# A change to a kernel

A Trainium2 kernel in raw Bass. Each change is traced through the code before it is run; then its result is given, and at the end why.

## The inputs

From the reference program:

~~~python
kernel_name = 'mk_perceiver_d2_seqx_r8_3d9806'
~~~

The reference program's inputs, by name, type and shape:

~~~text
x: float32 [32, 32, 128]
ctx_1024: float32 [32, 257, 128]
L0_attn_Wk: float32 [128, 128]
L0_attn_Wv: float32 [128, 128]
L0_attn_Wr: float32 [128, 128]
L0_attn_Wo: float32 [128, 128]
L0_attn_time_decay: float32 [128]
L0_attn_time_first: float32 [128]
L0_attn_time_mix_key: float32 [128]
L0_attn_time_mix_value: float32 [128]
L0_attn_time_mix_receptance: float32 [128]
L0_ffn_shared_up: float32 [512, 128]
L0_ffn_shared_gate: float32 [512, 128]
L0_ffn_shared_down: float32 [128, 512]
L0_ffn_routed_up: float32 [7, 512, 128]
L0_ffn_routed_gate: float32 [7, 512, 128]
L0_ffn_routed_down: float32 [7, 128, 512]
L0_ffn_router_w: float32 [7, 128]
L1_xattn_w1: float32 [128, 512]
L1_xattn_b1: float32 [512]
L1_xattn_w2: float32 [512, 128]
L1_xattn_b2: float32 [128]
L1_xattn_g1: float32 [128]
L1_xattn_beta1: float32 [128]
L1_xattn_g2: float32 [128]
L1_xattn_beta2: float32 [128]
L1_xattn_g3: float32 [128]
L1_xattn_beta3: float32 [128]
L1_attn_Wq: float32 [128, 128]
L1_attn_bq: float32 [128]
L1_attn_Wk: float32 [128, 128]
L1_attn_bk: float32 [128]
L1_attn_Wv: float32 [128, 128]
L1_attn_bv: float32 [128]
L1_attn_Wo: float32 [128, 128]
L1_attn_bo: float32 [128]
L1_attn_Whel: float32 [16, 64, 8]
L1_attn_bhel: float32 [16, 64]
L1_ffn_gate: float32 [128, 16]
L1_ffn_W1: float32 [16, 128, 256]
L1_ffn_b1: float32 [16, 256]
L1_ffn_W2: float32 [16, 256, 128]
L1_ffn_b2: float32 [16, 128]
~~~

## The kernel

This version passes the check below. Parts that the changes do not touch are left out, as marked.

~~~python
import math
from contextlib import ExitStack
import concourse.bass as bass
from concourse import mybir
F32 = mybir.dt.float32
F32R = mybir.dt.float32r
BF16 = mybir.dt.bfloat16
I32 = mybir.dt.int32
ALU = mybir.AluOpType
ACT = mybir.ActivationFunctionType
AX = mybir.AxisListType
P = 128
NSEQ, T, D = 32, 32, 128
NT = NSEQ * T // P
HT = NT // 2
HN = HT * P
SPT = P // T
SPH = SPT * HT
S = 257
EPS = 1e-5
NE0, FF0, TOP0 = 8, 512, 2
NE1, FF1, TOP1 = 16, 256, 3
FFD = 512
NH, HD, HP = 16, 8, 32
NEG = -1e38
# ... lines 26 to 46 left out
def build(nc, d):
    with ExitStack() as ctx:
        def sb(name, shape, dt=F32):
            return ctx.enter_context(nc.sbuf_tensor(name, shape, dt))
        def sem(name):
            return ctx.enter_context(nc.semaphore(name))
        turn = [ctx.enter_context(nc.psum_tensor(f"turn{k}", [P, 512], F32)) for k in range(2)]
        pair = [ctx.enter_context(nc.psum_tensor(f"pair{k}", [P, 2, 512], F32)) for k in range(3)]
        bank = [turn[k][:, :] for k in range(2)] + [pair[k][:, j, :] for k in range(3) for j in range(2)]
        vec = sb("vec", [P, VEC_W])
        mat = sb("mat", [P, MAT_W])
        row = sb("row", [P, ROW_W])
        con = sb("con", [P, CON_W])
        selb = sb("selb", [P, NE0 + 1 + NE1], BF16)
        mb2 = sb("mb2", [3 * NE1, D])
        identb = sb("identb", [P, P], BF16)
        zerob = sb("zerob", [P, P], BF16)
        cq, ck = sb("cq", [P, 1]), sb("ck", [P, 1])
        X = sb("X", [P, NT, D])
        Y = sb("Y", [P, NT, D])
        Y2b = sb("Y2b", [P, NT * D + 8])
        Y2 = Y2b[:, 0:NT * D].rearrange("p (t h) -> p t h", t=NT)
        YT = sb("YT", [P, NT * P])
        st = sb("st", [P, NT, 6])
        mv = sb("mv", [P, NT, 2])
        ve, ry, rt = sb("ve", [P, NT]), sb("ry", [P, NT]), sb("rt", [P, NT])
        nmx, ssum = sb("nmx", [P, NT]), sb("ssum", [P, NT])
        omt, tdn, step_bias = sb("omt", [P, 3]), sb("tdn", [P, 1]), sb("step_bias", [P, 2])
        hstat, lntiny = sb("hstat", [P, 48]), sb("lntiny", [P, 1])
        hc = sb("hc", [P, 28])
        eps = sb("eps", [P, 1])
        with nc.sbuf_tensor("arena", [P, NSEQ * (S + 2 * D)], F32) as arena:
            pass
# ... lines 80 to 92 stand in the diff
        wh = [sb(f"wh{k}", [P, W0C], F32R) for k in range(2)]
        wl = [sb(f"wl{k}", [P, W0C], F32R) for k in range(2)]
        xch = [sb(f"xch{k}", [P, HN], F32R) for k in range(2)]
        xcl = [sb(f"xcl{k}", [P, HN], F32R) for k in range(2)]
        ph = [sb(f"ph{k}", [P, HN], F32R) for k in range(2)]
        pl = [sb(f"pl{k}", [P, HN], F32R) for k in range(2)]
        def slot(k, n=1):
            return work[:, k * HN:(k + n) * HN]
# ... lines 101 to 105 left out
        def rcol(name):
            return row[:, ROW_AT[name][0]:ROW_AT[name][0] + D]
        def ccol(name):
            return con[:, CON_AT[name][0]:CON_AT[name][0] + CON_AT[name][1]]
        def half(buf, h):
            return buf[:, h * HT:(h + 1) * HT, :].rearrange("p t h -> p (t h)")
        def yt(h):
            return YT[:, h * HN:(h + 1) * HN]
        def blk(ap, i):
            return ap[:, i * P:(i + 1) * P]
# ... lines 116 to 122 stand in the diff
        later = lambda v: v.rearrange("p (b t) -> p b t", t=T)[:, :, 1:T]
        first = lambda v: v.rearrange("p (b t) -> p b t", t=T)[:, :, 0:1]
        run = [work[:, 17 * HN:18 * HN + 1], Y2b[:, 0:HN + 1], Y2b[:, HN + 2:2 * HN + 3]]
        rw = lambda h: rexp(h, 0)
# ... lines 127 to 133 stand in the diff
        aslot = lambda k: arena[:, k * HN:(k + 1) * HN]
        rot = lambda n: aslot(n % 8)
        dot_q, dot_k = (lambda u: aslot(8 + u % 3)), (lambda u, k: aslot(11 + 3 * k + u % 3))
        rslot = lambda k: arena_r[:, k * HN:(k + 1) * HN]
# ... lines 138 to 149 left out
        vb_at = [Y2b[:, 0:HN], wraw[:, 0:HN], arena[:, 30 * HN:31 * HN], arena[:, 31 * HN:32 * HN],
                 Y2b[:, HN:2 * HN], wraw[:, HN:2 * HN], wraw[:, 2 * HN:3 * HN], slot(17)]
# ... lines 152 to 156 left out
        HEL_HI = 11
# ... lines 158 to 161 left out
        first_pair = arena[:, 26 * HN:28 * HN]
        def parts_of(w):
            return gpart[:, 0:NT * 3 * w].rearrange("p (t n) -> p t n", t=NT)
# ... lines 165 to 170 stand in the diff
        tok_ready = sem("tok_ready")
        tr_done = sem("tr_done")
        feat_ready = sem("feat_ready")
# ... lines 174 to 185 stand in the diff
        f_h, f_relu, f_out, f_sum = (sem("f_" + n) for n in ("h", "relu", "out", "sum"))
        h_w, h_zero, h_mask, strips_loaded, qk_loaded = (sem(n) for n in ("h_w", "h_zero", "h_mask", "strips_loaded", "qk_loaded"))
        h_hel, h_sq, h_n2, h_inv, h_norm, h_d, h_dq, h_hk, h_qs, h_dk, h_v, h_vb = (
            sem("h_" + n) for n in ("hel", "sq", "n2", "inv", "norm", "d", "dq", "hk", "qs", "dk", "v", "vb"))
        h_s, h_sxa, h_sxd, h_sub, h_exp, h_sum, h_et, h_ets, h_pv, h_o, h_out, h_x = (
            sem("h_" + n) for n in ("s", "sxa", "sxd", "sub", "exp", "sum", "et", "ets", "pv", "o", "out", "x"))
        moe = [{n: sem(f"moe{k}_{n}") for n in (
            "wload", "whi", "wsplit", "gbc", "xcm", "xch", "xcp", "gate", "mm", "act", "mul", "hi", "prod", "down",
            "copied", "back", "x")} for k in range(2)]
        stored = sem("stored")
# ... lines 196 to 204 left out
        SUMMED = [[len(s) * (n - 1) + at + 1 + free["down"] for at in last]
                  for s, n, last, free in ((STEPS0, NE0 // 2, LAST0, FREE0), (STEPS1, NE1 // 4, LAST1, FREE1))]
        WC = FF0
        WCH0, WCH1 = W0C // WC, W1C // WC
        ph4 = [b[:, 0:HN] for b in ph] + [b[:, W1C:W1C + HN] for b in wh]
        pl4 = [b[:, 0:HN] for b in pl] + [b[:, W1C:W1C + HN] for b in wl]
# ... lines 211 to 218 left out
        block = ctx.enter_context(nc.Block())
        @block.sync
        def _(sp):
# ... lines 222 to 231 stand in the diff
            sp.dma_start(wraw[:, :], d["w0"][0]).then_inc(moe[0]["wload"], 16)
            a, w = MAT_AT["Whel"]
            sp.dma_start(mat[:, n:a], d["mat"][:, n:a]).then_inc(par_loaded, 16)
            sp.dma_start(mat[:, a + w:MAT_W], d["mat"][:, a + w:MAT_W]).then_inc(par_loaded, 16)
            sp.dma_start(row[:, :], d["row"].to_broadcast([P, ROW_W])).then_inc(par_loaded, 16)
            sp.dma_start(mb2[:, :], d["mb2"]).then_inc(par_loaded, 16)
            sp.wait_ge(h_zero, 1)
            blocks = lambda v: v.rearrange("p (b x) -> p b x", x=P)
            raw, bias = blocks(d["mat"][:, a:a + w]), blocks(d["hbias"])
            for s in range(4):
                for rep in range(3):
                    r = T * s + HD * rep
                    sp.dma_start(hc[r:r + HD, 0:8], d["vec"][T * s:T * s + HD, VEC_AT["bqD"][0]:VEC_AT["bqD"][0] + 8])\
# ... lines 245 to 259 left out
            for k, (w, cols, n) in enumerate(((d["w0"], W0C, NE0), (d["w1"], W1C, NE1 // 2))):
                m = moe[k]
                if k == 1:
                    sp.wait_ge(c_x, 2 * NT)
                    sp.dma_start(first_pair, w[0]).then_inc(m["wload"], 16)
                    sp.wait_ge(h_pv, len(HEL))
                with sp.Fori(1, n) as e:
                    sp.wait_ge(m["wsplit"], (WCH0, WCH1)[k] * e)
# ... lines 268 to 270 left out
            for h in range(2):
                sp.wait_ge(moe[1]["x"], h + 1)
                sp.dma_start(ov[:, h * HT:(h + 1) * HT, :], X[:, h * HT:(h + 1) * HT, :]).then_inc(stored, 16)
            sp.wait_ge(stored, 32)
        @block.tensor
        def _(pe):
            turns = [0]
            def turn4(src):
# ... lines 279 to 283 left out
                for i in range(HT):
                    last = pe.transpose(blk(bank[n % 2], i), src(i), ident)
# ... lines 286 to 291 left out
            def cross(call, between=None):
                def scores(t):
                    u = NT * call + t
# ... lines 295 to 300 stand in the diff
                                         start=True, stop=True)
                    last.then_inc(c_scores, 1)
                def turn_probs(t):
                    u = NT * call + t
# ... lines 305 to 307 left out
                    b = bank[4 + u % 2]
                    for c in range(2):
                        last = pe.transpose(blk(b, c), blk(cprobs(t), c), ident)
# ... lines 311 to 317 stand in the diff
                    o = bank[6 + u % 2]
                    for j in range(SPT):
                        for c in range(2):
                            last = pe.matmul(o[T * j:T * j + T, 0:D], cpT(t)[:, c * P + T * j:c * P + T * j + T],
                                             z[:, SPT * t + j, c, :], start=c == 0, stop=c == 1)
# ... lines 323 to 334 left out
            def logits(name, ne, call, tiles):
                for t in tiles:
                    last = pe.matmul(LOGITS[call][:, t * NE1:t * NE1 + ne], blk(YT, t), mcol(name), start=True, stop=True)
                last.then_inc(m_logits, 1)
            def turn_gates(rows, call):
                pe.wait_ge(m_parts, call + 1)
                for h in range(2):
# ... lines 342 to 344 left out
                    last.then_inc(m_gT, 1)
# ... lines 346 to 350 left out
            acc = [bank[6], bank[7]]
            def idle(n, b):
                for k in range(n):
                    pe.matmul(bank[b], zerob[:, :], g3b[:, 0:HN], start=True, stop=True)
            def moe0():
                m = moe[0]
                def spread(expert, un, g):
# ... lines 358 to 361 left out
                    pe.matmul(GBC0, selb[:, bass.ds(expert, 1)].to_broadcast([P, P]),
                              g3b[:, h * HN:(h + 1) * HN], start=True, stop=True).then_inc(m["gbc"], 1)
# ... lines 364 to 391 left out
                def down(i, q, whole):
# ... lines 393 to 396 left out
                    mm3(acc[h], wh[k][:, c], wl[k][:, c], ph[q % 2][:, :], pl[q % 2][:, :], opens, whole)\
                        .then_inc(m["down"], 1)
                def body(i, last):
                    for q in range(len(STEPS0)):
# ... lines 401 to 403 left out
                        elif q + 2 >= ready and (not last or q + 2 < len(STEPS0)):
# ... lines 405 to 415 left out
                def first_gates():
                    shared_value(3)
                    for q in range(3):
# ... lines 419 to 425 stand in the diff
                    bodies(pe, NE0 // 2, body, 1)
                    turn_back(m, 1)
                return first_values, first_gates, main
            def moe1():
                m = moe[1]
                pe.sem_inc(m["down"], FREE1["down"])
                def spread(i, q):
# ... lines 433 to 436 left out
                    pe.matmul(bank[h], selb[:, bass.ds(expert + (NE0 + 1), 1)].to_broadcast([P, P]),
                              g3b[:, h * HN:(h + 1) * HN], start=True, stop=True).then_inc(m["gbc"], 1)
                def up(i, q):
                    k, h, f = STEPS1[q % len(STEPS1)]
                    base = len(STEPS1) * i
                    cols = slice(h * HN, (h + 1) * HN)
# ... lines 443 to 448 left out
                def down(i, q, whole):
# ... lines 450 to 452 left out
                    mm3(acc[h], wh[1 - k // 2][:, c], wl[1 - k // 2][:, c], ph4[q % 4], pl4[q % 4], False, whole)\
# ... lines 454 to 457 left out
                pe.wait_ge(y_lo2, 2)
                up(0, 2)
# ... lines 460 to 473 stand in the diff
                            if (q + 3) % NF1 == 0:
                                spread(i, q + 3)
                            up(i, q + 3)
                        down(i, q, last and q in LAST1)
# ... lines 478 to 496 stand in the diff
                pe.matmul(o, mix_w(0, g), yt(h), start=True, stop=False)
                pe.matmul(o.rearrange("p (b t) -> p b t", t=T)[:, :, 1:T], mix_w(1, g),
# ... lines 499 to 515 left out
            for h in range(2):
                if h == 1:
                    idle(7, 7)
# ... lines 519 to 562 left out
            for h in range(2):
# ... lines 564 to 566 left out
                for f in range(FFD // P):
# ... lines 568 to 572 left out
                    pe.matmul(bank[2 + u % 2], blk(mcol("dw1"), f), yt(h), start=True, stop=True).then_inc(f_h, 1)
# ... lines 574 to 580 left out
            def dots(u, w):
# ... lines 582 to 598 left out
                mm3(bank[w], blk(xch[w], g), blk(xcl[w], g), yTh[:, cols], yTl[:, cols], True, True).then_inc(h_d, 1)
# ... lines 600 to 728 left out
        def _(act):
            count = {"turn": 0, "step": 0, "norm": 0}
            def step(ins):
                count["step"] += 1
                ins.then_inc(act_step, 1)
                act.wait_ge(act_step, count["step"])
            def copy_turned(dst):
# ... lines 736 to 738 left out
                act.activation(dst, bank[n % 2], ACT.Copy).then_inc(feat_ready, 1)
            def inverse_std(*halves):
# ... lines 741 to 744 left out
                act.activation(ry[:, hs], ry[:, hs], ACT.Exp, scale=-0.5).then_inc(n_inv, 1)
            def round_turned(h):
                act.wait_ge(feat_ready, count["turn"])
                c = slice(h * HN, (h + 1) * HN)
                act.activation(yTh[:, c], YT[:, c], ACT.Copy).then_inc(y_hi, 1)
            def weights_hi(m, load, k, c, free):
# ... lines 751 to 753 left out
                cols = slice(c * WC, (c + 1) * WC)
                act.activation(wh[k][:, cols], wraw[:, cols], ACT.Copy).then_inc(m["whi"], 1)
            scale = float(D) ** -0.5
# ... lines 757 to 772 stand in the diff
            inverse_std(0)
            act.wait_ge(rw_loaded, 32)
            act.activation(tdn[:, :], vcol("td"), ACT.Exp).then_inc(r_decay, 1)
            act.wait_ge(r_omt, 2)
            for g, (w, mix) in enumerate((("Wk", "tmk"), ("Wv", "tmv"), ("Wr", "tmr"))):
                act.activation(mix_w(0, g), mcol(w), ACT.Copy, scale=vcol(mix)).then_inc(r_w, 1)
                act.activation(mix_w(1, g), mcol(w), ACT.Copy, scale=omt[:, g:g + 1]).then_inc(r_w, 1)
# ... lines 780 to 784 left out
            for h in range(2):
# ... lines 786 to 789 left out
                act.activation(rexp(h, 1), rexp(h, 1), ACT.Exp, scale=-1.0).then_inc(r_exp, 1)
                act.wait_ge(r_relu, 2 * h + 2)
                act.activation(rexp(h, 0), rexp(h, 0), ACT.Exp, scale=-1.0).then_inc(r_exp, 1)
                act.wait_ge(r_arg, 2 * h + 2)
                act.activation(rexp(h, 2), rexp(h, 2), ACT.Exp, scale=-1.0).then_inc(r_exp, 1)
                act.wait_ge(r_kvr, 4 + 2 * h)
                act.activation(rmix(h, 2), bank[4 + 3 * h], ACT.Exp, scale=-1.0).then_inc(r_er, 1)
            for h in range(2):
                inverse_std(h)
                copy_turned(yt(h))
# ... lines 800 to 806 stand in the diff
            def body0(i, last):
                m, base = moe[0], len(STEPS0) * i
                peeled = isinstance(i, int) and i == 0
# ... lines 810 to 815 left out
                for q in range(len(STEPS0)):
# ... lines 817 to 819 left out
                    elif q + 1 < len(STEPS0):
                        silu(q + 1)
                    un = q // NF0
                    if f == 1 and not (last and un == 3) and not (peeled and un == 0):
                        act.wait_ge(m["xcm"], 4 * i + un + FREE0["xcm"])
                        act.wait_ge(m["mm"], NF0 * (4 * i + un) + FREE0["mm"])
                        act.activation(xch[(un + 1) % 2][:, :], GBC0, ACT.Copy).then_inc(m["xch"], 1)
# ... lines 827 to 833 left out
                    act.activation(ph[q % 2][:, :], UP0[q % 4], ACT.Copy).then_inc(m["hi"], 1)
# ... lines 835 to 874 left out
            def squares(m):
                if m >= 2:
                    act.wait_ge(h_n2, m - 1)
                for j in range(2):
                    n = 2 * m + j
                    act.wait_ge(h_hel, n + 1)
                    act.activation(sq(m)[:, j * HN:(j + 1) * HN], bank[2 + n % 4], ACT.Square).then_inc(h_sq, 1)
            def inverse(m):
                act.wait_ge(h_n2, m + 1)
                step(act.activation(n2(m), n2(m), ACT.Ln, scale=float(2 ** 20), bias=lntiny[:, :]))
                act.activation(n2(m), n2(m), ACT.Exp, scale=-0.5, bias=(cq, ck)[m % 2][:, :]).then_inc(h_inv, 1)
# ... lines 886 to 901 left out
            def key(u):
# ... lines 903 to 914 left out
            for u in range(len(HEL) + 2):
# ... lines 916 to 920 left out
                if u >= 2:
# ... lines 922 to 925 left out
                    act.activation(ex(u - 2), sx(u - 2), ACT.Exp, scale=0.5 * float(HD) ** -0.5).then_inc(h_exp, 1)
# ... lines 927 to 930 left out
                if u >= 2:
# ... lines 932 to 934 left out
                    act.activation(ets(u - 2), bank[0], ACT.Copy).then_inc(h_ets, 1)
# ... lines 936 to 952 left out
            act.sem_inc(m["act"], FREE1["act"])
            inverse_std(1)
# ... lines 955 to 961 stand in the diff
                act.wait_ge(m["mm"], base + q + 1)
                act.wait_ge(m["mul"], base + q - 1 + FREE1["mul"])
# ... lines 964 to 968 left out
            def body1(i, last):
                m, base = moe[1], len(STEPS1) * i
                for q in range(len(STEPS1)):
                    act.wait_ge(m["mul"], base + q + 1 + FREE1["mul"])
                    act.wait_ge(m["down"], base + q - 3 + FREE1["down"])
                    act.activation(ph4[q % 4], UP1[q % 4], ACT.Copy).then_inc(m["hi"], 1)
# ... lines 975 to 978 left out
            for h in range(2):
                act.wait_ge(m_g3, 3 + h)
                c = slice(h * HN, (h + 1) * HN)
                act.activation(g3f[:, c], g3b[0:3 * NE1, c], ACT.Copy).then_inc(m_gf, 1)
# ... lines 983 to 986 left out
        def _(pool):
# ... lines 988 to 994 left out
            pool.wait_ge(con_loaded, 16)
            pool.tensor_copy(identb[:, :], ident)
            pool.memset(g3b[:, :], 0.0)
            pool.tensor_copy(selb[:, :], con[:, CON_AT["sel0"][0]:CON_AT["sel1"][0] + CON_AT["sel1"][1]])\
                .then_inc(pool_step, 1)
            pool.wait_ge(pool_step, 1)
# ... lines 1001 to 1003 left out
            pool.tensor_tensor(omt[:, :], omt[:, :], vcol("tmk", 0, 3), ALU.subtract).then_inc(r_omt, 1)
            pool.wait_ge(par_loaded, 4 * 16)
            pool.sem_inc(const_ready, 1)
            def y_rest(h, n):
                pool.wait_ge(y_hi, n)
                c = slice(h * HN, (h + 1) * HN)
                pool.tensor_tensor(yTl[:, c], YT[:, c], yTh[:, c].bitcast(F32), ALU.subtract).then_inc(y_lo, 1)
# ... lines 1011 to 1028 left out
            for rep in (1, 2):
                pool.tensor_copy(qk[:, :, HD * rep:HD * rep + HD], qk[:, :, 0:HD]).then_inc(pool_step, 1)
            pool.wait_ge(qk_loaded, 12 * 16)
            pool.wait_ge(h_mask, 7)
            pool.tensor_scalar(hc[:, 0:8], hc[:, 0:8], m_bias, None, ALU.add).then_inc(pool_step, 1)
            pool.wait_ge(strips_loaded, 64 * 16)
            whole = HEL_HI * P + T
            parts = [(wh[0][:, 0:whole], mcol("Whel", 0, whole)), (wl[0][:, 0:5 * P], mcol("Whel", HEL_HI * P, 5 * P))]
            for w, raw in parts:
                pool.tensor_scalar(w, raw, m_third, None, ALU.mult).then_inc(pool_step, 1)
            pool.wait_ge(pool_step, 4)
# ... lines 1040 to 1042 left out
            for hi, lo, w in strips:
                pool.tensor_copy(hi, w).then_inc(pool_step, 1)
            pool.wait_ge(pool_step, 8)
            for w, raw in parts:
                pool.tensor_tensor(w, raw, w.bitcast(F32), ALU.subtract)
            for hi, lo, w in strips:
                last = pool.tensor_tensor(lo, w, hi.bitcast(F32), ALU.subtract)
            last.then_inc(h_w, 1)
            def stack_q(u):
                pool.wait_ge(h_dq, u + 1)
                s = two_rows(stack(u, 0))
                pool.tensor_tensor(s, by_parity(dot_q(u)), s.bitcast(F32), ALU.subtract).then_inc(h_qs, 1)
            def add_squares(m):
# ... lines 1056 to 1059 left out
                pool.tensor_tensor(n2(m).rearrange("p (j m) -> p j m", j=2), s4[:, :, 0], s4[:, :, 1], ALU.add)\
# ... lines 1061 to 1065 left out
            def pair_lo(src, load, k, c):
                cols = slice(c * WC, (c + 1) * WC)
                pool.wait_ge(moe[1]["whi"], WCH1 * load + c + 1)
# ... lines 1069 to 1074 stand in the diff
                if u + 1 < len(HEL):
                    stack_q(u + 1)
                add_squares(2 * u + 1)
# ... lines 1078 to 1096 left out
            pool.wait_ge(m_parts, 2)
            bodies(pool, NE1 // 4, pool_body1)
        @block.vector
        def _(dve):
            count = {"step": 0, "norm": 0}
            def step(ins):
                count["step"] += 1
                ins.then_inc(dve_step, 1)
                dve.wait_ge(dve_step, count["step"])
# ... lines 1106 to 1141 left out
            def cross(call, between=None):
                def top(t):
                    dve.wait_ge(c_scores, NT * call + t + 1)
# ... lines 1145 to 1147 left out
                def last_key(t):
# ... lines 1149 to 1153 left out
                    dve.scalar_tensor_tensor(v, zkey[:, t, :], weight, v, ALU.mult, ALU.add).then_inc(c_key, 1)
                def result(t):
                    dve.wait_ge(c_key, NT * call + t + 1)
                    dve.wait_ge(c_out, NT * call + t + 1)
                    o = bank[6 + t % 2]
                    if call == 0:
                        dve.tensor_tensor(X[:, t, :], o[:, 0:D], X[:, t, :], ALU.add).then_inc(c_x, 1)
                    else:
                        dve.scalar_tensor_tensor(Y2[:, t, :], o[:, 0:D], ssum[:, t:t + 1], Y2[:, t, :],
                                                 ALU.mult, ALU.add).then_inc(c_x, 1)
                if call == 1:
                    top(0)
                    top(1)
                for t in range(NT + 2):
                    if t < NT:
                        u = NT * call + t
# ... lines 1170 to 1178 left out
                    if call == 1 and t + 2 < NT:
                        top(t + 2)
                dve.wait_ge(c_x, (call + 1) * NT)
            def second_rest(n):
                dve.wait_ge(y_hi, n)
# ... lines 1184 to 1210 stand in the diff
                r, g = gr[:, :, 0:w], gp[:, :, 0:w]
                step(dve.tensor_copy(p3[0], g))
                step(dve.tensor_tensor(r, g, p3[0], ALU.subtract))
                step(dve.tensor_copy(p3[1], r))
                step(dve.tensor_tensor(r, r, p3[1], ALU.subtract))
                dve.tensor_copy(p3[2], r).then_inc(m_parts, 1)
                if meanwhile is not None:
                    meanwhile()
                for h in range(2):
                    dve.wait_ge(m_gT, 2 * call + h + 1)
                    src = GATES_T[call][h][0:3 * w, 0:HN]
                    c = slice(h * HN, (h + 1) * HN)
                    dve.tensor_copy(g3b[0:3 * w, c], src).then_inc(m_g3, 1)
            def add_experts(m, h):
                dve.wait_ge(m["back"], h + 1)
                dve.tensor_tensor(half(X, h), BACK[h], half(X, h), ALU.add).then_inc(m["x"], 1)
            dve.wait_ge(x_loaded, 16)
            layernorm((0, 1), X, Y)
            in_strip = ident.rearrange("p (s x) -> p s x", x=T)
            dve.wait_ge(h_zero, 1)
            for m, v in ((m_even, in_strip[:, 0:4:2, 0:8]), (m_odd, in_strip[:, 1:4:2, 0:8]), (m_second, in_strip[:, :, 8:16]),
                         (m_third, in_strip[:, :, 16:24]), (m_bias, in_strip[:, :, 24:T]), (m_rest, in_strip[:, :, 25:26])):
# ... lines 1233 to 1239 stand in the diff
                    dve.wait_ge(c_x, HT)
                    var[0] = statistics((0,), X)
                if t == NT:
# ... lines 1243 to 1248 stand in the diff
            step(dve.tensor_scalar(tdn[:, :], tdn[:, :], -1.0, None, ALU.mult))
            newseq = ccol("newseq").rearrange("p (a t) -> p a t", a=1).to_broadcast([P, SPH, T])
            step(dve.tensor_tensor(step_bias[:, 0:1], tdn[:, :], vcol("tf"), ALU.add))
            dve.tensor_scalar(step_bias[:, 1:2], step_bias[:, 0:1], -1.0, None, ALU.mult)
            step(dve.tensor_scalar(tdt.rearrange("p (b t) -> p b t", t=T), newseq, tdn[:, :], None, ALU.add))
            normal((1,), X, Y, var[1])
            mx, num, den = (r[:, 1:HN + 1] for r in run)
            mxp, nump, denp = (r[:, 0:HN] for r in run)
            for h in range(2):
                K, past, kept = bank[2 + 3 * h], rexp(h, 0), rexp(h, 2)
                dve.wait_ge(r_kvr, 2 * h + 1)
                step(dve.tensor_tensor_scan(mx, tdt, K, NEG, ALU.add, ALU.max))
                step(dve.scalar_tensor_tensor(past, mxp, vcol("tf"), K, ALU.subtract, ALU.subtract))
                step(dve.tensor_scalar(kept, past, -FAR, None, ALU.max))
                dve.memset(first(past), NEG).then_inc(r_arg, 1)
                dve.memset(first(kept), 0.0).then_inc(r_arg, 1)
            def out_projected(h):
                dve.wait_ge(r_out, h + 1)
                step(dve.tensor_tensor(half(X, h), MIXED_OUT[h], half(X, h), ALU.add))
                var[h] = statistics((h,), X)
            for h in range(2):
# ... lines 1270 to 1273 left out
                step(dve.tensor_tensor(kv, E2S, V, ALU.mult))
                dve.tensor_tensor_scan(num, E1S, kv, 0.0, ALU.mult, ALU.add)
                dve.tensor_tensor_scan(den, E1S, E2S, 0.0, ALU.mult, ALU.add)
# ... lines 1277 to 1279 left out
                step(dve.tensor_tensor(top, E, V, ALU.mult))
                dve.tensor_tensor(later(top), later(nump), later(top), ALU.add)
                step(dve.tensor_tensor(later(E), later(denp), later(E), ALU.add))
                if h == 1:
                    normal((0,), X, Y, var[0])
                dve.wait_ge(r_er, h + 1)
                step(dve.scalar_tensor_tensor(mo, rmix(h, 2), 1.0, E, ALU.add, ALU.mult))
                step(dve.reciprocal(mo, mo))
                dve.tensor_tensor(rw(h), top, mo, ALU.mult).then_inc(r_rw, 1)
            out_projected(1)
            normal((1,), X, Y, var[1])
            dve.wait_ge(const_ready, 1)
            m = moe[0]
            dve.sem_inc(m["mul"], FREE0["mul"])
# ... lines 1294 to 1305 stand in the diff
            def input_lo(un, g):
                dve.wait_ge(m["xch"], g + 1)
                dve.tensor_tensor(xcl[un % 2][:, :], GBC0, xch[un % 2][:, :].bitcast(F32), ALU.subtract)\
                    .then_inc(m["xcp"], 1)
            def gated(i, q):
# ... lines 1311 to 1314 left out
                dve.tensor_tensor(up, act_out[q % 2], up, ALU.mult).then_inc(m["mul"], 1)
# ... lines 1316 to 1342 left out
            for h in range(2):
# ... lines 1344 to 1349 left out
                dve.tensor_scalar(nmx[:, hs], nmx[:, hs], -float(D) ** -0.5, None, ALU.mult).then_inc(a_masked, 1)
# ... lines 1351 to 1377 left out
            def decoder_sum(h):
# ... lines 1379 to 1381 left out
                step(dve.tensor_tensor(v, v, along("b2"), ALU.add))
                dve.wait_ge(f_out, h + 1)
                dve.tensor_tensor(half(Y2, h), bank[4 + h], half(Y2, h), ALU.add).then_inc(f_sum, 1)
# ... lines 1385 to 1429 left out
            def softmax_shift(u):
# ... lines 1431 to 1435 left out
                dve.tensor_tensor(s3, s3, top, ALU.subtract).then_inc(h_sub, 1)
            def softmax_sum(u):
# ... lines 1438 to 1440 left out
                dve.reciprocal(r, r).then_inc(h_sum, 1)
            def result(u):
# ... lines 1443 to 1452 left out
                if g == 3:
                    dve.wait_ge(h_o, u + 1)
                    v = Y[:, h * HT:(h + 1) * HT, :]
                    dve.tensor_tensor(v, v, along("bv"), ALU.add).then_inc(tok_ready, 1)
                    xv = X[:, h * HT:(h + 1) * HT, :]
                    step(dve.tensor_tensor(xv, xv, along("bo"), ALU.add))
            def add_out(h):
                dve.wait_ge(h_out, h + 1)
                dve.tensor_tensor(half(X, h), bank[1], half(X, h), ALU.add).then_inc(h_x, 1)
# ... lines 1462 to 1465 left out
            for u in range(len(HEL) + 2):
# ... lines 1467 to 1476 left out
                if 2 <= u <= 5:
                    value_blocks(HT + u - 2, blk(bank[0], u - 2))
                if u == 9:
                    var[0] = statistics((0,), X)
# ... lines 1481 to 1485 left out
                if u == 0:
                    normal((1,), X, Y, var[1])
                if u >= 2:
                    result(u - 2)
            normal((0,), X, Y, var[0])
            add_out(1)
            m = moe[1]
            dve.sem_inc(m["mul"], FREE1["mul"])
            dve.sem_inc(m["prod"], FREE1["prod"])
# ... lines 1495 to 1502 stand in the diff
            routing_parts(NE1, 1)
            def weigh(i, q):
                base = len(STEPS1) * i
# ... lines 1506 to 1509 left out
                dve.tensor_tensor(UP1[q % 4], act_out[q % 2], bank[h], ALU.mult).then_inc(m["mul"], 1)
            def body1(i, last):
                for q in range(len(STEPS1)):
# ... lines 1513 to 1515 left out
                    dve.tensor_tensor(pl4[q % 4], UP1[q % 4], ph4[q % 4].bitcast(F32), ALU.subtract)\
                        .then_inc(m["prod"], 1)
            weigh(0, 0)
            bodies(dve, NE1 // 4, body1)
# ... lines 1520 to 1615 left out
~~~

## The check

Each version is built for the chip and then run in the instruction-level simulator with its race detector on. The run must end, and the outputs must be finite and agree with the reference within bounds. A version can fail by a data race, a semaphore race, a deadlock, NaN or inf, wrong values, a read of memory that it has not written, or a refusal by the build. The simulator fills memory that was never written with NaN and refuses most reads of bytes that still belong to an earlier tile.

## Change 1, to the kernel above

~~~diff
--- before.py
+++ after.py
@@ -80,13 +80,15 @@
         arena_r = sb("arena_r", [P, NSEQ * (S + 2 * D)], F32R)
         zT = arena[:, 0:NSEQ * S].rearrange("p (b s) -> p b s", s=S)
         z = arena[:, NSEQ * S:NSEQ * (S + 2 * D)].rearrange("p (b c h) -> p b c h", c=2, h=D)
+        TURNED = 2
+        rows_of = lambda t, k: z[:, SPT * t + 2 * k:SPT * t + 2 * k + 2, :, :].rearrange("p b c h -> p (b c h)")
         zkey = sb("zkey", [P, NT, D])
         pkey = sb("pkey", [P, NT])
         work = sb("work", [P, 18 * HN + 8])
         W0C, W1C = 3 * FF0, 2 * 2 * FF1
         yTh, yTl = sb("yTh", [P, NT * P], F32R), sb("yTl", [P, NT * P], F32R)
         gp, gq, gr = (sb(n, [P, NT, NE1]) for n in ("gp", "gq", "gr"))
-        gs1 = sb("gs1", [P, NT])
+        gs1, gs2 = sb("gs1", [P, NT]), sb("gs2", [P, NT])
         gpart = sb("gpart", [P, NT * 3 * NE1], BF16)
         g3b = sb("g3b", [P, NT * P], BF16)
         wraw = sb("wraw", [P, W0C])
@@ -116,7 +118,6 @@
         ident = ccol("ident")
         cprobs = lambda t: work[:, t * 260:t * 260 + S]
         cpT = lambda t: work[:, 2200 + t * 256:2200 + (t + 1) * 256]
-        zlast, seqT = work[0:SPT, 5000:5000 + NT * D], work[0:SPT, 6100:6100 + P]
         rmix = lambda h, g: slot(3 * h + g)
         rexp = lambda h, k: slot(6 + 4 * h + k)
         mo, tdt = slot(15), slot(16)
@@ -127,7 +128,8 @@
         mix_w = lambda s, g: work[:, 13 * HN + (3 * s + g) * D:13 * HN + (3 * s + g + 1) * D]
         act_out = [slot(1), slot(2)]
         moe_copy = lambda h: slot(5 + h)
-        g3f = work[0:3 * NE1, 7 * HN:9 * HN]
+        g3f = arena_r[0:3 * NE1, 18 * HN:20 * HN]
+        mb2_parts = [arena_r[0:3 * NE1, 20 * HN + k * D:20 * HN + (k + 1) * D] for k in range(2)]
         sprob, spT, smask = (lambda h: slot(11 + h)), (lambda h: slot(13 + h)), (lambda h: slot(15 + h))
         hid = lambda h: slot(4 * h, 4)
         HEL = [(u // 4, u % 4) for u in range(8)]
@@ -165,6 +167,8 @@
         x_loaded, con_loaded, par_loaded, zl_loaded = sem("x_loaded"), sem("con_loaded"), sem("par_loaded"), sem("zl_loaded")
         zT_loaded, z_loaded = ([sem(f"{n}_loaded{t}") for t in range(NT)] for n in ("zT", "z"))
         rw_loaded = sem("rw_loaded")
+        z_turned, z_copied = sem("z_turned"), sem("z_copied")
+        TURN_AT = [(2, 3), (6, 7)]
         dve_step, act_step, pool_step = sem("dve_step"), sem("act_step"), sem("pool_step")
         const_ready = sem("const_ready")
         eps_ready, n_var, n_inv = sem("eps_ready"), sem("n_var"), sem("n_inv")
@@ -174,12 +178,11 @@
         y_hi, y_lo, y_lo2 = sem("y_hi"), sem("y_lo"), sem("y_lo2")
         c_scores, c_max, c_probs, c_key, c_ptr, c_pT, c_out, c_x = (
             sem("c_" + n) for n in ("scores", "max", "probs", "key", "ptr", "pT", "out", "x"))
-        k_turned, k_seq, k_spread, k_key = (sem("k_" + n) for n in ("turned", "seq", "spread", "key"))
         r_decay = sem("r_decay")
         r_omt, r_w, r_kvr, r_er, r_arg, r_relu, r_exp, r_rw, r_out = (
             sem("r_" + n) for n in ("omt", "w", "kvr", "er", "arg", "relu", "exp", "rw", "out"))
-        m_logits, m_shift, m_exp, m_parts, m_gT, m_g3, m_gf = (
-            sem("m_" + n) for n in ("logits", "shift", "exp", "parts", "gT", "g3", "gf"))
+        m_logits, m_shift, m_exp, m_parts, m_gT, m_g3, m_gf, m_b2 = (
+            sem("m_" + n) for n in ("logits", "shift", "exp", "parts", "gT", "g3", "gf", "b2"))
         LOGITS, MIXED_OUT = [bank[0], bank[6]], [bank[2], bank[6]]
         GATES_T = [[b.bitcast(BF16) for b in two] for two in (bank[6:8], bank[0:2])]
         a_scores, a_masked, a_out, a_y2 = (sem("a_" + n) for n in ("scores", "masked", "out", "y2"))
@@ -222,10 +225,15 @@
             xv = d["x"].rearrange("(t p) h -> p t h", p=P)
             sp.dma_start(X[:, :, :], xv).then_inc(x_loaded, 16)
             sp.dma_start(con[:, :], d["con"]).then_inc(con_loaded, 16)
-            sp.dma_start(zlast[:, :], d["zlast"].rearrange("s t h -> s (t h)")).then_inc(zl_loaded, 16)
             for t in range(NT):
                 sp.dma_start(zT[:, SPT * t:SPT * t + SPT, :], d["zT"][t]).then_inc(zT_loaded[t], 16)
-                sp.dma_start(z[:, SPT * t:SPT * t + SPT, :, :], d["z"][t]).then_inc(z_loaded[t], 16)
+                if t >= TURNED:
+                    sp.dma_start(z[:, SPT * t:SPT * t + SPT, :, :], d["z"][t]).then_inc(z_loaded[t], 16)
+                if t == TURNED:
+                    last_rows = d["zlast"].rearrange("s t h -> s (t h)")
+                    for j in range(SPT):
+                        sp.dma_start(zkey[T * j:T * j + T, :, :].rearrange("p t h -> p (t h)"),
+                                     last_rows[j:j + 1, :].to_broadcast([T, NT * D])).then_inc(zl_loaded, 16)
             sp.dma_start(vec[:, :], d["vec"]).then_inc(rw_loaded, 16)
             n = MAT_AT["dw1"][0]
             sp.dma_start(mat[:, 0:n], d["mat"][:, 0:n]).then_inc(rw_loaded, 16)
@@ -295,6 +303,8 @@
                     pe.wait_ge(zT_loaded[t], 16)
                     if u >= 2:
                         pe.wait_ge(c_probs, u - 1)
+                    else:
+                        pe.wait_ge(z_copied, u + 1)
                     for j in range(SPT):
                         b = SPT * t + j
                         last = pe.matmul(bank[2 + u % 2][T * j:T * j + T, 0:S], YT[:, b * T:(b + 1) * T], zT[:, b, :],
@@ -311,7 +321,10 @@
                     last.then_inc(c_ptr, 1)
                 def weigh(t):
                     u = NT * call + t
-                    pe.wait_ge(z_loaded[t], 16)
+                    if u < TURNED:
+                        pe.wait_ge(z_copied, 3 + u)
+                    elif u < NT:
+                        pe.wait_ge(z_loaded[t], 16)
                     pe.wait_ge(c_pT, u + 1)
                     if u >= 2:
                         pe.wait_ge(c_x, u - 1)
@@ -419,7 +432,7 @@
                         if q:
                             idle(2, 7)
                         gate(0, q)
-                    idle(8, 7)
+                    idle(2, 7)
                 def main():
                     pe.wait_ge(m_g3, 2)
                     pe.wait_ge(y_lo2, 1)
@@ -460,14 +473,16 @@
                 pe.wait_ge(m_shift, 2)
                 for h in range(2):
                     pe.matmul(acc[h], zerob[:, :], g3b[:, h * HN:(h + 1) * HN], start=True, stop=False)
-                idle(28, 5)
+                idle(25, 5)
                 turn_gates(3 * NE1, 1)
                 for h in range(2):
                     pe.wait_ge(m_g3, 3 + h)
                     spread(0, 2 * h)
+                pe.wait_ge(m_b2, 2)
                 for h in range(2):
                     pe.wait_ge(m_gf, h + 1)
-                    pe.matmul(acc[h], mb2[:, :], g3f[:, h * HN:(h + 1) * HN], start=False, stop=False)
+                    for b2 in mb2_parts:
+                        pe.matmul(acc[h], b2, g3f[:, h * HN:(h + 1) * HN], start=False, stop=False)
                 def body(i, last):
                     for q in range(len(STEPS1)):
                         if not last or q + 3 < len(STEPS1):
@@ -478,19 +493,21 @@
                 bodies(pe, NE1 // 4, body)
                 for h in range(2):
                     turn_back(m, h)
-            def spread_keys():
-                pe.transpose(bank[6][0:SPT, 0:P], ccol("seq4"), ident).then_inc(k_turned, 1)
-                pe.wait_ge(zl_loaded, 16)
-                pe.wait_ge(k_seq, 1)
-                for h in range(2):
-                    pe.matmul(bank[4 + h], seqT[:, :], zlast[:, h * HN:(h + 1) * HN], start=True, stop=True)\
-                        .then_inc(k_spread, 1)
+            def turn_rows(t):
+                pe.wait_ge(zT_loaded[t], 16)
+                for k in range(2):
+                    for i in range(4):
+                        b, c = SPT * t + 2 * k + i // 2, i % 2
+                        last = pe.transpose(blk(bank[TURN_AT[t][k]], i), zT[:, b, c * P:(c + 1) * P], ident)
+                    last.then_inc(z_turned, 1)
             pe.wait_ge(con_loaded, 16)
-            spread_keys()
+            pe.wait_ge(pool_step, 1)
+            idle(3, 4)
+            turn_rows(0)
             for h in range(2):
                 n = turn4(lambda i: Y[:, h * HT + i, :])
+            turn_rows(1)
             pe.wait_ge(feat_ready, n)
-            pe.wait_ge(k_key, 2)
             cross(0)
             def mixed(h, g):
                 o = bank[2 + 3 * h + g]
@@ -757,16 +774,18 @@
             LN_EXP = "natural_log_exp_and_others"
             act.preload_act_table_set(LN_EXP)
             act.wait_ge(eps_ready, 1)
-            act.wait_ge(k_turned, 1)
-            act.activation(seqT[:, :], bank[6][0:SPT, 0:P], ACT.Copy).then_inc(k_seq, 1)
             inverse_std(0, 1)
+            def copy_rows(t):
+                for k in range(2):
+                    act.wait_ge(z_turned, 2 * t + k + 1)
+                    act.activation(rows_of(t, k), bank[TURN_AT[t][k]], ACT.Copy).then_inc(z_copied, 1)
             act.preload_act_table(ACT.Gelu_apprx_tanh)
-            for h in range(2):
-                act.wait_ge(k_spread, h + 1)
-                act.activation(half(zkey, h), bank[4 + h], ACT.Copy).then_inc(k_key, 1)
+            copy_rows(0)
             for h in range(2):
                 copy_turned(yt(h))
             for t in range(NT):
+                if t == 1:
+                    copy_rows(1)
                 act.wait_ge(c_scores, t + 1)
                 act.activation(cprobs(t), bank[2 + t % 2][:, 0:S], ACT.Gelu_apprx_tanh).then_inc(c_probs, 1)
             act.preload_act_table_set(LN_EXP)
@@ -800,7 +819,7 @@
                 round_turned(h)
             act.wait_ge(const_ready, 1)
             act.wait_ge(m_shift, 1)
-            act.activation(gq[:, :, 0:NE0 - 1], gq[:, :, 0:NE0 - 1], ACT.Exp).then_inc(m_exp, 1)
+            act.activation(gp[:, :, 1:NE0], gq[:, :, 1:NE0], ACT.Exp).then_inc(m_exp, 1)
             def copy_sum(m, h):
                 act.wait_ge(m["down"], SUMMED[m is moe[1]][h])
                 act.activation(moe_copy(h), bank[6 + h], ACT.Copy).then_inc(m["copied"], 1)
@@ -955,7 +974,7 @@
             copy_turned(yt(1))
             round_turned(1)
             act.wait_ge(m_shift, 2)
-            act.activation(gq[:, :, 0:NE1], gq[:, :, 0:NE1], ACT.Exp).then_inc(m_exp, 1)
+            act.activation(gp[:, :, 0:NE1], gq[:, :, 0:NE1], ACT.Exp).then_inc(m_exp, 1)
             def relu(i, q):
                 base = len(STEPS1) * i
                 m = moe[1]
@@ -1069,6 +1088,9 @@
                 pool.tensor_tensor(wl[1 - k][:, cols], src[:, cols], wh[1 - k][:, cols].bitcast(F32), ALU.subtract)\
                     .then_inc(moe[1]["wsplit"], 1)
             y_rest(0, 3)
+            pool.tensor_copy(mb2_parts[0], mb2[:, :]).then_inc(m_b2, 1)
+            pool.wait_ge(m_b2, 1)
+            pool.tensor_tensor(mb2_parts[1], mb2[:, :], mb2_parts[0].bitcast(F32), ALU.subtract).then_inc(m_b2, 1)
             stack_q(0)
             for u in range(len(HEL)):
                 add_squares(2 * u)
@@ -1184,27 +1206,30 @@
                 dve.tensor_tensor(yTl[:, HN:2 * HN], yt(1), yTh[:, HN:2 * HN].bitcast(F32), ALU.subtract).then_inc(y_lo2, 1)
             def over_experts(v, ne):
                 return v[:, :].rearrange("p (t a) -> p t a", a=1).to_broadcast([P, NT, ne])
-            def softmax_router(ne, r0, call):
+            def shifted_logits(ne, r0, call):
                 dve.wait_ge(m_logits, 2 * call + 2)
                 lg = LOGITS[call][:, 0:NT * NE1].rearrange("p (t e) -> p t e", e=NE1)[:, :, 0:ne]
                 step(dve.tensor_reduce(gs1[:, :], lg, AX.X, ALU.max))
-                dve.tensor_tensor(gq[:, :, 0:ne], lg, over_experts(gs1, ne), ALU.subtract).then_inc(m_shift, 1)
-                dve.wait_ge(m_exp, call + 1)
-                step(dve.tensor_reduce(gs1[:, :], gq[:, :, 0:ne], AX.X, ALU.add))
-                step(dve.reciprocal(gs1[:, :], gs1[:, :]))
-                step(dve.tensor_tensor(gp[:, :, r0:r0 + ne], gq[:, :, 0:ne], over_experts(gs1, ne), ALU.mult))
-            def keep_top(k, ne, r0, rev):
+                dve.tensor_tensor(gq[:, :, r0:r0 + ne], lg, over_experts(gs1, ne), ALU.subtract).then_inc(m_shift, 1)
+                dve.wait_ge(m_shift, call + 1)
+            def keep_top(k, ne, r0, rev, call):
                 pv, qv, rv = (b[:, :, r0:r0 + ne] for b in (gp, gq, gr))
                 order = ccol(rev).rearrange("p (a e) -> p a e", a=1).to_broadcast([P, NT, ne])
-                step(dve.tensor_copy(qv, pv))
                 for j in range(k):
-                    step(dve.tensor_reduce(gs1[:, :], qv, AX.X, ALU.max))
-                    step(dve.tensor_tensor(rv, qv, over_experts(gs1, ne), ALU.is_equal))
-                    step(dve.tensor_tensor(rv, rv, order, ALU.mult))
+                    if j == 0:
+                        step(dve.scalar_tensor_tensor(rv, qv, 0.0, order, ALU.is_equal, ALU.mult))
+                    else:
+                        step(dve.tensor_reduce(gs1[:, :], qv, AX.X, ALU.max))
+                        step(dve.tensor_tensor(rv, qv, over_experts(gs1, ne), ALU.is_equal))
+                        step(dve.tensor_tensor(rv, rv, order, ALU.mult))
+                    if j == 1 and call == 0:
+                        step(dve.tensor_reduce(gs2[:, :], pv, AX.X, ALU.add))
                     step(dve.tensor_reduce(gs1[:, :], rv, AX.X, ALU.max))
                     step(dve.tensor_tensor(rv, rv, over_experts(gs1, ne), ALU.is_equal))
-                    step(dve.scalar_tensor_tensor(qv, rv, -2.0, qv, ALU.mult, ALU.add))
-                step(dve.scalar_tensor_tensor(pv, qv, 0.0, pv, ALU.is_lt, ALU.mult))
+                    if j == 0:
+                        dve.wait_ge(m_exp, call + 1)
+                    step(dve.scalar_tensor_tensor(qv, rv, NEG, qv, ALU.mult, ALU.add))
+                step(dve.scalar_tensor_tensor(pv, qv, 0.5 * NEG, pv, ALU.is_lt, ALU.mult))
                 step(dve.tensor_reduce(gs1[:, :], pv, AX.X, ALU.add))
             def routing_parts(w, call, meanwhile=None):
                 p3 = [parts_of(w)[:, :, a * w:(a + 1) * w] for a in range(3)]
@@ -1233,7 +1258,7 @@
                 dve.tensor_reduce(m, v, AX.XY, ALU.add).then_inc(h_mask, 1)
             dve.wait_ge(h_mask, 6)
             dve.tensor_tensor(m_third, m_third, m_rest, ALU.add).then_inc(h_mask, 1)
-            dve.wait_ge(k_key, 2)
+            dve.wait_ge(zl_loaded, 16 * SPT)
             var = [0, 0]
             def first_half(t):
                 if t == 5:
@@ -1243,6 +1268,7 @@
                     normal((0,), X, Y, var[0])
             cross(0, first_half)
             var[1] = statistics((1,), X)
+            dve.memset(gp[:, :, 0:1], 1.0)
             for r in run:
                 dve.memset(r[:, 0:1], 0.0)
             dve.wait_ge(r_decay, 1)
@@ -1294,12 +1320,11 @@
             dve.sem_inc(m["prod"], FREE0["prod"])
             dve.sem_inc(m["xcm"], FREE0["xcm"])
             second_rest(2)
-            softmax_router(NE0 - 1, 1, 0)
-            keep_top(TOP0, NE0 - 1, 1, "rev0")
-            step(dve.tensor_scalar(gs1[:, :], gs1[:, :], 1e-9, None, ALU.add))
+            shifted_logits(NE0 - 1, 1, 0)
+            keep_top(TOP0, NE0 - 1, 1, "rev0", 0)
+            step(dve.scalar_tensor_tensor(gs1[:, :], gs2[:, :], 1e-9, gs1[:, :], ALU.mult, ALU.add))
             step(dve.reciprocal(gs1[:, :], gs1[:, :]))
             step(dve.tensor_tensor(gp[:, :, 1:NE0], gp[:, :, 1:NE0], over_experts(gs1, NE0 - 1), ALU.mult))
-            step(dve.memset(gp[:, :, 0:1], 1.0))
             def scale_input(un, g):
                 dve.wait_ge(m["gbc"], g + 1)
                 dve.tensor_tensor(GBC0, GBC0, yt(un % 2), ALU.mult).then_inc(m["xcm"], 1)
@@ -1495,8 +1520,8 @@
             dve.wait_ge(h_x, 2)
             layernorm((1,), X, Y)
             second_rest(6)
-            softmax_router(NE1, 0, 1)
-            keep_top(TOP1, NE1, 0, "rev1")
+            shifted_logits(NE1, 0, 1)
+            keep_top(TOP1, NE1, 0, "rev1", 1)
             step(dve.tensor_scalar(gs1[:, :], gs1[:, :], 1e-12, None, ALU.max))
             step(dve.reciprocal(gs1[:, :], gs1[:, :]))
             step(dve.tensor_tensor(gp[:, :, :], gp[:, :, :], over_experts(gs1, NE1), ALU.mult))
~~~

### Trace

1. Hunks in order.
   - Layout: adds `TURNED = 2`, `rows_of` and `gs2` [P, 8]; drops `zlast`/`seqT`; moves `g3f` from `work` to `arena_r` columns 9216:10240; adds `mb2_parts` at 10240:10496.
   - Semaphores: adds `z_turned`, `z_copied`, `m_b2`; drops the `k_*` four; `TURN_AT` names banks 2, 3, 6, 7.
   - sync: no z DMA for t = 0, 1; four broadcast DMAs fill `zkey`.
   - PE: new waits in `scores`/`weigh`; shorter idles; `mb2` product in two F32R matmuls; `turn_rows` and an early `idle(3, 4)` replace `spread_keys`.
   - ACT: `copy_rows`; exp goes from `gq` to `gp`.
   - Pool: splits `mb2`.
   - DVE: waits `zl_loaded` 64; routing works on shifted logits; `gp` column 0 is set early.

2. Turned data. `rows_of(t, k)` covers sequences 4t+2k and 4t+2k+1 with both chunks, 2·2·128 = 512 columns. `turn_rows` puts block i from `b = SPT*t + 2*k + i//2`, `c = i % 2`. For t=1, k=1, i=3: b=7, c=1, and the target's fourth block is z[:, 7, 1, :]. The orders match. Chunks reach key 255, inside S=257; key 256 goes through `zkey`. Each transpose is [128,128] fp32 with `ident`, the form `turn4` uses, four to one 2 KiB bank.

3. Are banks 2 and 3 free for the scores? ACT's copies increment `z_copied` to 1 (bank 2) and 2 (bank 3). `scores(0)` writes bank 2 after `z_copied` 1, and `scores(1)` bank 3 after 2. From u=2 the old wait `c_probs, u - 1` applies, and ACT issued both copies before any probs. Ordered.

4. Banks 6 and 7. Copies 3 and 4 read them. `weigh(0)` writes bank 6 after `z_copied` 3, which also covers copies 1 and 2 that filled its rows 0..3. `weigh(1)` writes bank 7 and reads rows 4..7 after 4; both halves of t=1 are then landed. `weigh(2)` waits `z_loaded[2]`. In call 1, u=8 and up wait for no z, but PE already met all these waits in call 0.

5. Can the new waits form a cycle? PE: `turn_rows(0)`, two `turn4`, `turn_rows(1)`, then `feat_ready`, then cross. ACT: inverse_std, copies 1 and 2 (`z_turned` 1, 2), `copy_turned` twice, probs(0), copies 3 and 4 (`z_turned` 3, 4), probs(1). `turn_rows(1)` needs only `zT_loaded[1]`; its banks 6, 7 wait for nobody. Scores for t=0 and 1 need copies 1 and 2, issued by ACT before it waits `c_scores`. `weigh(0)` needs copy 3, which ACT reaches after probs(0). No circle.

6. `idle(3, 4)` reads `zerob` and `g3b`. `memset(g3b)` precedes the `selb` copy that raises `pool_step` to 1, and Pool waits for 1 right there, so it is the first increment. PE waits `pool_step` 1. The write of `zerob` is in left-out lines; those printed do not show it. Bank 4's next user is PE itself in `turn_probs`.

7. Removed waits. `k_key` gave PE banks 4/5 and gave DVE `zkey`; banks 4/5 now have no foreign reader at that point. `zkey` comes from four DMAs on one semaphore. The Trainium skill's DMA page warns that an intermediate count shows nothing about which DMA landed, but DVE waits `16 * SPT` = 64, the full total. Destination rows 32j..32j+31 receive `last_rows[j]`, the sequence of that token within the tile; 1024 columns on both sides. `last_key`, the printed reader, is on DVE.

8. Routing, call 0. `gq[:, :, 1:8]` = logit − max, with `m_shift` raised and awaited by DVE. ACT reads `gq[:, :, 1:NE0]` and writes `gp` 1:8. Meanwhile DVE touches only `gr` and `gs1` and reads `gq`. Its first write into `gq` follows `wait_ge(m_exp, call + 1)`, so ACT's read is over. `gs2` reduces `pv` at j=1, later than that wait; TOP0=2 reaches j=1. `gs2` is therefore written before `scalar_tensor_tensor(gs1, gs2, 1e-9, gs1)`.

9. Values. At j=0 the maximum is exactly 0, so `is_equal` 0.0 marks it, times `order` for ties. Adding `rv*NEG` gives about −1e38; the next maximum skips it. Three different experts are chosen at most, so none is hit twice and nothing overflows. `qv < -5e37` picks them and `pv` is the exp. Old weight: (e/Z)/(S/Z + 1e-9) = e/(S + 1e-9·Z), which is the new one. Call 1: S ≥ 1, so the 1e-12 floor is idle and e/S remains.

10. `gp` column 0: memset after `cross(0)`, read in `routing_parts` many `step` waits later on DVE. ACT writes columns 1:8 in call 0, so 1.0 survives; in call 1 it overwrites all 16 after `m_shift` 2, past DVE's call 0 reads.

11. `mb2_parts`. Pool has waited `par_loaded` 64, so `mb2` is loaded. The high part is written, `m_b2` 1 awaited, the low part written and raised to 2; PE waits 2. Pool touches SBUF only. Both operands are F32R written as F32R; K=48, N=512. High plus low restores `mb2`, and `g3f` holds bf16 values. `acc` was opened with `start=True`.

12. Do columns 10240:10496 still belong to z (b=7) when Pool writes? Pool passed `y_hi` 3. By the printed count, moe0 takes 1 and 2 and moe1 ends at 6, so 3 is the HEL stage's rounding, fed by DVE work after cross(1)'s `c_x` 16; these matmuls are finished.

13. Do other buffers use slots 18 to 20 during the HEL stage? Printed users are 0..7, 8..10, 11..16, 26..27 and 30..31. Lines 138 to 149 and 158 to 161 are left out and may place more; the printed lines show no overlap. ACT writes `g3f` after `m_g3` 3+h, behind the HEL stage's DVE results.

14. Space grows by `gs2`, 32 bytes per partition; no total can be formed. Idle counts change timing only.

15. No printed line yields a fault. The riskiest accesses are `mb2_parts` living in slot 20 through the HEL stage, where part of the map is hidden, and `weigh(0)` into bank 6, closed by `pe.wait_ge(z_copied, 3 + u)`. A pass is expected; if wrong, an overlap in the arena could show as a race.

Verdict before the run: it passes the check (chance of passing: 84 in 100).

### Result

The version failed with a data race.

~~~text
RaceCondition: Single-core race (core 0)
READ(con) without proper synchronization with prior op WRITE(con) that updates con_loaded to 16, but this READ only waited on con_loaded >= 0. The prior op is SDMA packets on HWDGE queue of SP (qSPDynamicHW) engines 0,1,2,3,4,5,6,7,8,9,10,11,12,13,14,15 (#1 on engine 0).
Prior Instruction I-53 :  SP DMACopy out=[dt.float32@con_set:[[375, 128], [1, 375]]] in=[dt.float32@in_con_set:[[375, 128], [1, 375]]] queue=qSPDynamicHW mode=Copy oob_is_err=True cce_op=AluOpType.bypass single_packet=False ant_dge_precooked=True  update:S[con_loaded]+=16
Current Instruction I-4515 : DVE TensorReduce wait:S[h_zero]>=1 out=[dt.float32@hc_set+16:[[28, 128], [1, 1]]] in=[dt.float32@con_set:[[375, 128], [64, 2], [1, 8]]] op=AluOpType.add axis=AxisListType.XY  update:S[h_mask]++1
~~~

## Trying a fix

The message names a DVE `tensor_reduce` into `hc` that reads `con` with `con_loaded` known only as 0, against the SP load that raises it to 16. It is the mask loop over `in_strip`, a view of `ident`; its own wait is `h_zero` 1. Before the change, PE waited `con_loaded` 16 and raised `k_turned`; ACT waited for that before `inverse_std(0, 1)`, which raises `n_inv`. The left-out `layernorm` likely waits `n_inv`, so DVE learned of the load indirectly. The change drops `k_turned`, and the remaining printed waits carry nothing about `con`. DVE needs its own wait ahead of the masks; that also covers its later `newseq` and `rev` reads. PE and Pool already wait `con_loaded`; ACT's `z_turned` wait follows PE's, so no other printed place needs mending.

~~~diff
--- before.py
+++ after.py
@@ -1252,4 +1252,5 @@
             dve.wait_ge(x_loaded, 16)
             layernorm((0, 1), X, Y)
+            dve.wait_ge(con_loaded, 16)
             in_strip = ident.rearrange("p (s x) -> p s x", x=T)
             dve.wait_ge(h_zero, 1)
~~~

The single `con` DMA adds 16, so `con_loaded` 16 means the whole tensor has landed before the first mask reads it. SP issues that DMA without waiting for another engine, so the new wait cannot close a cycle, and no space is added. The remaining risk is a second fault hidden by this early stop: another order that `k_turned` or `k_key` carried through left-out lines, or an overlap of `mb2_parts` or `g3f` in the arena. A pass is likelier than not. Chance of passing: 79 in 100.

The patched version passed the check.

The run confirms that ordering DVE's mask reads behind the load of `con` cures the fault in the simulator; the patched version was not run on a chip. No part of the change is given up, and the wait stands directly before the first printed reader that needs it. That `layernorm` carried the old order through `n_inv` rests on left-out lines and was not tested alone.

## Why change 1 failed

The deciding rule is in the Trainium skill's DMA page: only a DMA's full completion count shows that its data landed, and sharing a queue does not order a DMA behind an earlier DMA's writes. DVE's wait on `x_loaded` therefore says nothing of the load of `con`, which SP issues after that of `X`. Before the change the protection was an accident of a handshake made for `seqT`. A chip could build the masks in `hc` from stale bytes if the load were late.

The trace in hindsight. Step 7 went wrong. Under "Removed waits" it dealt with `k_key` alone and left out the deleted `act.wait_ge(k_turned, 1)`. It treated a wait as protecting only the buffers named beside it. Following that wait back to PE and forward to DVE, and then reading the mask block for its own waits, would have raised the question. Step 5 walked ACT's new order, but only in search of a cycle. Step 15's "No printed line yields a fault" was false too: the printed mask loop reads `con`, and no printed DVE wait ahead of it reaches that load any more; its forecast of a pass fell with it.

Step 12 has a wrong count. z begins at column 32·257 = 8224 and each b takes 256 columns, so 10240:10496 holds the last 32 columns of b=7 and the first 224 of b=8, not b=7 alone. That does not touch the reported fault.

To carry over. When a change removes a semaphore handshake between engines, list every completion, of a load or of an instruction, that it also carried to later readers or writers, and check that each of them is still ordered after that completion, for example by some chain of waits, which for a load like that of `con` here means its full count.
